# A change to a kernel

A Trainium2 kernel in Tile for eight cores. Each change is traced through the code before it is run; then its result is given, and at the end why.

## The inputs

From the reference program:

~~~python
kernel_name = 'mk_xattn_ffn_d1_seqx_r4_7722c1'
~~~

The reference program's inputs, by name, type and shape, before any split over the cores:

~~~text
x: bfloat16 [32, 128, 256]
ctx_512: bfloat16 [32, 128, 128]
L0_xattn_Wq: bfloat16 [256, 256]
L0_xattn_bq: bfloat16 [256]
L0_xattn_Wk: bfloat16 [128, 256]
L0_xattn_bk: bfloat16 [256]
L0_xattn_Wv: bfloat16 [128, 256]
L0_xattn_bv: bfloat16 [256]
L0_xattn_Wo: bfloat16 [256, 256]
L0_xattn_bo: bfloat16 [256]
L0_ffn_router_w: bfloat16 [256, 8]
L0_ffn_router_b: bfloat16 [8]
L0_ffn_routed_w1: bfloat16 [8, 256, 128]
L0_ffn_routed_w3: bfloat16 [8, 256, 128]
L0_ffn_routed_w2: bfloat16 [8, 128, 256]
L0_ffn_shared_w1: bfloat16 [2, 256, 128]
L0_ffn_shared_w3: bfloat16 [2, 256, 128]
L0_ffn_shared_w2: bfloat16 [2, 128, 256]
~~~

## The kernel

This version passes the check below.

~~~python
import concourse.bass as bass
import concourse.tile as tile
from concourse import mybir
from concourse.libnrt import PhysicalAddress, get_dma_mask_from_physical, logical_to_physical_core_id
from concourse.masks import make_identity
class Plan:
    def __init__(self):
        self.t = {}
    def key(self, name):
        return name if isinstance(name, str) else ".".join(str(x) for p in name for x in (p if isinstance(p, tuple) else (p,)))
    def add(self, name, fn):
        self.t[self.key(name)] = fn
    def fn(self, name):
        return self.t.get(self.key(name))
ORDER = """
st1.0 wu.0 st1.1 ctt ag1.1 ag1.0 wu.2 ctv wu.1 ep1.0 st1.2 pw1.0 kp.1 ag1.2 st1.3 kp.0 bqf ln1.1 bkp ln1.0
kv.1.0 ag1.3 lt.0 ep1.1 kv.0.0 pw1.1 kv.1.1 xv.0 vp.0 vp.1 ln1.3 ln1.2 lq.0.0 kv.0.1 lq.0.1 qv.0.0 qv.0.1 xb.2
lt.1 sc.0.0 xv.1 xb.1 vv.1 ex.0.0 sc.0.2 xb.0 ex.0.1 vv.0 lq.1.0 ex.0.3 xb.3 sc.1.0 qv.1.0 ex.0.2 sc.1.2
ex.1.0 lq.1.1 av.0.0 ex.1.2 qv.1.1 av.0.2 ex.1.3 sc.3.2 rc.0 ex.1.1 om.0 sc.2.0 ex.3.2 sc.2.2 ex.2.1 ot.0
ex.2.0 av.1.0 ov.0 ex.2.3 sc.3.0 ex.2.2 av.1.2 ex.3.0 rd.0 rc.1 ex.3.1 wo.0 om.1 ex.3.3 ot.1 st2.0 av.3.0 tbl
ov.1 av.3.2 ag2.0 ep2.0 rd.1 pw2.0 rc.3 wo.1 na.0 av.2.0 st2.1 av.2.2 ag2.1 nt.0 ep2.1 pw2.1 nv.0 rc.2 up.0.8
na.1 om.2 nt.1 om.3 si.0.8 ot.2 nv.1 ot.3 ov.2 rl.0 mu.0.8 ov.3 wo.2 lg.0 mx.0 wo.3 st2.2 d.0 up.0.1 th.0
ag2.2 mi.0 gt.0 oh.0 ep2.2 st2.3 om2.0 up.0.0 si.0.1 gp.0 ag2.3 pw2.2 ep2.3 mu.0.1 gtr.0 pw2.3 si.0.0 na.2
up.0.3 gTv.0 na.3 gw.0 nt.2 mu.0.0 si.0.3 nt.3 nv.2 dn.0.8 mu.0.3 nv.3 up.2.1 ck0 rl.2 ck1 up.1.3 si.2.1 lg.2
mx.2 up.1.0 si.1.3 mi.2 d.2 up.1.8 oh.2 th.2 si.1.0 mu.1.3 gbe.0 gt.2 up.0.2 si.1.8 mu.1.0 om2.2 ckm up.1.1
si.0.2 mu.1.8 gp.2 gtr.2 mu.2.1 dn.1.8 mu.0.2 gTv.2 up.2.8 si.1.1 ckv gw.2 up.3.3 mu.1.1 si.2.8 up.1.2 mu.2.8
si.3.3 up.2.2 mu.3.3 si.1.2 up.2.3 mu.1.2 si.2.2 sg.1.3 up.2.0 sg.1.1 si.2.3 sg.0.0 dn.1.1 sg.0.2 gbe.2 si.2.0
sg.0.3 dn.0.2 sg.1.2 mu.2.3 dn.0.3 dn.1.2 mu.2.2 dn.1.3 sg.1.0 mu.2.0 dn.1.0 sg.0.1 dn.0.0 rc0.1.0 dn.0.1
dn.2.8 up.3.2 rc0.0.0 up.3.8 si.3.2 up.3.0 si.3.8 sg.2.0 guard sg.2.1 dn.2.0 si.3.0 send.0 sg.2.2 dn.2.1
sg.2.3 mu.3.2 dn.2.3 up.3.1 sg.3.2 mu.3.8 mu.3.0 si.3.1 dn.3.8 dn.3.2 sg.3.0 sg.3.3 dn.2.2 mu.3.1 dn.3.3
rc0.2.0 dn.3.0 sg.3.1 dn.3.1 send.1 rc0.3.128 rc0.3.0 send.2
"""
NCORE = 8
F32 = mybir.dt.float32
BF = mybir.dt.bfloat16
FP = mybir.dt.float16
U32 = mybir.dt.uint32
I32 = mybir.dt.int32
ACT = mybir.ActivationFunctionType
ALU = mybir.AluOpType
ET = mybir.EngineType
NH = 16
DK = 16
EPS = 1e-5
MODE = ("AAAAA", "AAAAA", "AAAAA", "AAAAA")
OV_A = (3,)
NA_A = ()
NV_A = (3,)
def input_shard_spec():
    rows = (("core_a", "core_b", "hbm"), None, None)
    return {"x": rows, "ctx_512": rows}
def kernel(tc: tile.TileContext, ins: dict, outs: list) -> None:
    nc = tc.nc
    out = outs[0]
    x_d, ctx_d = ins["x"], ins["ctx_512"]
    V, S, G, T, SP = nc.vector, nc.scalar, nc.gpsimd, nc.tensor, nc.sync
    with (
        tc.sbuf_pool(name="const", bufs=1) as cp,
        tc.sbuf_pool(name="work", bufs=1) as wk,
        tc.sbuf_pool(name="ring", bufs=4) as rg,
        tc.tile_pool(name="dram", bufs=1, space=bass.MemoryType.DRAM) as dp,
        tc.tile_pool(name="ps_s", bufs=6, space=bass.MemoryType.PSUM) as ps_s,
        tc.tile_pool(name="ps_a", bufs=1, space=bass.MemoryType.PSUM) as ps_a,
    ):
        xs = cp.tile([128, 4, 256], BF, name="xs")
        cs = cp.tile([128, 4, 128], BF, name="cs")
        wq = cp.tile([128, 2, 256], BF, name="wq")
        wkk = cp.tile([128, 256], BF, name="wkk")
        wv = cp.tile([128, 256], BF, name="wv")
        wo = cp.tile([128, 2, 256], BF, name="wo")
        rw = cp.tile([128, 2, 8], BF, name="rw")
        w1 = cp.tile([128, 10, 2, 128], BF, name="w1")
        w3 = cp.tile([128, 10, 2, 128], BF, name="w3")
        w2 = cp.tile([128, 10, 256], BF, name="w2")
        rb = cp.tile([128, 8], BF, name="rb")
        bqk = cp.tile([128, 2, 2], BF, name="bqk")
        bqf = cp.tile([128, 2, 2], F32, name="bqf")
        bvo = cp.tile([128, 2, 256], BF, name="bvo")
        xb = cp.tile([128, 4, 256], FP, name="xb")
        lands = [cp.tile([128, NCORE, n, 256], BF, name="land%d" % i) for i, n in enumerate((2, 1, 1))]
        res = cp.tile([128, 4, 256], BF, name="res")
        idb = cp.tile([128, 128], BF, name="idb")
        idf = cp.tile([128, 128], FP, name="idf")
        ones = cp.tile([128, 128], BF, name="ones")
        vaug = cp.tile([128, 4, NH, DK + 1], FP, name="vaug")
        mhalf = cp.tile([128, 4], F32, name="mhalf")
        ckt = [cp.tile([128, 4 * NH], (F32, BF)[i], name="ckt%d" % i) for i in range(2)]
        low = cp.tile([1, 1], I32, name="low")
        slows = {n: cp.tile([128, 2, 128], BF, name="slow" + n) for n in ("s", "h", "hg", "m", "mg")}
        smx = cp.tile([128, 4], F32, name="smx")
        snm = cp.tile([128, 4], F32, name="snm")
        sE = cp.tile([128, 4, 128], BF, name="sE")
        iot = cp.tile([128, 8], U32, name="iot")
        par = cp.tile([128, 2], F32, name="par")
        bkp = cp.tile([128, 2], F32, name="bkp")
        pi = cp.tile([128, 1], I32, name="pi")
        pj = cp.tile([128, 1], I32, name="pj")
        actd = cp.tile([128, 2], F32, name="actd")
        ctT = wk.tile([128, 4, 128], BF, name="ctT")
        ke = [wk.tile([128, 2, 512], FP, name="ke%d" % p) for p in range(2)]
        qT = wk.tile([128, 4, 2, 128], FP, name="qT")
        rza = wk.tile([128, 4, NH], F32, name="rza")
        xn2T = wk.tile([128, 2, 512], FP, name="xn2T")
        gb = wk.tile([128, 8, 512], FP, name="gb")
        acc2 = [ps_a.tile([128, 2, 256], F32, name="acc%d" % i) for i in range(2)]
        acc = [acc2[b % 2][:, b // 2, :] for b in range(4)]
        xr = x_d.rearrange("b p d -> p b d")
        def wview(n):
            return ins[n].rearrange("e (p k) h -> p e k h", k=2)
        ALL = {ET.PE, ET.Activation, ET.DVE, ET.Pool, ET.SP}
        def front():
            SP.dma_start(out=xs[:, 0:2, :], in_=xr[:, 0:2, :])
            S.dma_start(out=cs[:], in_=ctx_d.rearrange("b p d -> (b p) d").rearrange("(p j) d -> p j d", j=4))
            V.memset(ones[:, 0:128], 1.0)
            make_identity(nc, idb[:])
            V.memset(rb[:].bitcast(F32), 0.0)
            SP.dma_start(out=xs[:, 2:4, :], in_=xr[:, 2:4, :])
            S.dma_start(out=wkk[:], in_=ins["L0_xattn_Wk"][:, :])
            SP.dma_start(out=wq[:], in_=ins["L0_xattn_Wq"].rearrange("(p k) n -> p k n", k=2))
            with nc.allow_non_contiguous_dma(reason="biases, one element per partition"):
                for i, n in enumerate(("bq", "bk")):
                    S.dma_start(out=bqk[:, i, :], in_=ins["L0_xattn_" + n].rearrange("(m p) -> p m", p=128))
            SP.dma_start(out=wv[:], in_=ins["L0_xattn_Wv"][:, :])
            SP.dma_start(out=bvo[:, 0, :], in_=ins["L0_xattn_bv"][:].unsqueeze(0).to_broadcast([128, 256]))
            SP.dma_start(out=bvo[:, 1, :], in_=ins["L0_xattn_bo"][:].unsqueeze(0).to_broadcast([128, 256]))
            SP.dma_start(out=wo[:], in_=ins["L0_xattn_Wo"].rearrange("(p k) n -> p k n", k=2))
            SP.dma_start(out=rb[0:1, :], in_=ins["L0_ffn_router_b"][:].unsqueeze(0))
            SP.dma_start(out=rw[:], in_=ins["L0_ffn_router_w"].rearrange("(p k) e -> p k e", k=2))
            SP.dma_start(out=w1[:, 8:10], in_=wview("L0_ffn_shared_w1"))
            SP.dma_start(out=w3[:, 8:10], in_=wview("L0_ffn_shared_w3"))
            SP.dma_start(out=w2[:, 8:10], in_=ins["L0_ffn_shared_w2"].rearrange("e p d -> p e d"))
            SP.dma_start(out=w1[:, 0:8], in_=wview("L0_ffn_routed_w1"))
            SP.dma_start(out=w3[:, 0:8], in_=wview("L0_ffn_routed_w3"))
            SP.dma_start(out=w2[:, 0:8], in_=ins["L0_ffn_routed_w2"].rearrange("e p d -> p e d"))
            S.activation(actd[:], ones[:, 0:2], ACT.Exp, scale=0.0)
            wm = ps_s.tile([128, 512], F32, name="wm", tag="s")
            for _ in range(5):
                T.matmul(wm[:], lhsT=ones[:, 0:128], rhs=ones[:, 0:1].to_broadcast([128, 512]), start=True, stop=True)
            V.memset(mhalf[:], -0.5)
            V.memset(vaug[:, :, :, DK:DK + 1], 1.0)
            G.iota(pi[:], pattern=[[1, 1]], base=0, channel_multiplier=1)
            V.tensor_scalar(pj[:], pi[:], 4, 1, op0=ALU.logical_shift_right, op1=ALU.bitwise_and)
            G.iota(iot[:], pattern=[[1, 8]], base=0, channel_multiplier=0, allow_small_or_imprecise_dtypes=True)
            V.tensor_copy(idf[:], idb[:])
            V.tensor_copy(par[:, 1:2], pj[:])
            V.tensor_scalar(par[:, 0:1], par[:, 1:2], -1.0, 1.0, op0=ALU.mult, op1=ALU.add)
        P = Plan()
        D = {}
        slow = {}
        def ps(tag, key, shape, dt=F32):
            if slow:
                n = shape[1] if len(shape) == 2 else shape[1] * shape[2] if len(shape) == 3 else shape[1] * shape[2] * shape[3]
                v = slow["ps"][0:shape[0], :]
                v = (v if dt == F32 else v.bitcast(dt))[:, 0:n]
                if len(shape) == 3:
                    v = v.rearrange("p (a b) -> p a b", b=shape[2])
                if len(shape) == 4:
                    v = v.rearrange("p (a b c) -> p a b c", b=shape[2], c=shape[3])
                D[key] = v
                return v
            D[key] = ps_s.tile(shape, dt, name=key[0] if isinstance(key, tuple) else key, tag=tag)
            return D[key]
        def ring(name, bufs):
            return slow[name] if slow else rg.tile([128, 2, 128], BF, name=name, bufs=bufs)
        def add(name, eng, dur, deps, fn, **kw):
            P.add(name, fn)
        C = 0.0008
        mv1 = [wk.tile([128, 2, 2], F32, name="mv1%d" % h) for h in range(2)]
        ve1 = [wk.tile([128, 2], F32, name="ve1%d" % h) for h in range(2)]
        rs1 = [wk.tile([128, 2], F32, name="rs1%d" % h) for h in range(2)]
        xn1 = [wk.tile([128, 2, 256], FP, name="xn1%d" % h) for h in range(2)]
        xT1 = [wk.tile([128, 2, 256], FP, name="xT1%d" % h) for h in range(2)]
        st1 = [wk.tile([128, 6], F32, name="st1%d" % b) for b in range(4)]
        def t_ln1(h):
            mv, ve, rs, xn, xT = mv1[h], ve1[h], rs1[h], xn1[h], xT1[h]
            for j in range(2):
                b = 2 * h + j
                add(("st1", b), "V", 0.335, [], lambda b=b: V.bn_stats(st1[b][:], xs[:, b, :]), ready=(2.47, 3.5)[h])
                add(("ag1", b), "V", 0.075, [("st1", b)], lambda b=b, j=j: V.bn_aggr(mv[:, j, :], st1[b][:]))
            add(("ep1", h), "V", 0.07, [("ag1", 2 * h), ("ag1", 2 * h + 1)], lambda: V.tensor_scalar(ve[:], mv[:, :, 1], EPS, None, op0=ALU.add))
            add(("pw1", h), "G", 0.664, [("ep1", h)], lambda: G.tensor_tensor(rs[:], ve[:], mhalf[:, 0:2], op=ALU.pow))
            for j in range(2):
                b = 2 * h + j
                e = "G" if b == 3 else "V"
                add(("ln1", b), e, 1.19 if e == "G" else 0.256, [("pw1", h)], lambda b=b, j=j, e=e: (G if e == "G" else V).tensor_scalar(
                    xn[:, j, :], xs[:, b, :], mv[:, j, 0:1], rs[:, j:j + 1], op0=ALU.subtract, op1=ALU.mult))
            def lt():
                px = ps("s", ("px", h), [128, 2, 2, 128], FP)
                for k in range(2):
                    for j in range(2):
                        T.transpose(px[:, k, j, :], xn[:, j, k::2], idf[:])
            add(("lt", h), "P", 512 * C, [("ln1", 2 * h), ("ln1", 2 * h + 1)], lt, alloc=[("s", ("px", h))])
            add(("xv", h), "V", 0.331, [("lt", h)], lambda: V.tensor_copy(xT[:], D["px", h][:].rearrange("p k j t -> p k (j t)")), uses=[("px", h)])
            for m in range(2):
                tag = "s"
                def lq(m=m, tag=tag):
                    pq = ps(tag, ("pq", h, m), [128, 2, 128])
                    for k in range(2):
                        T.matmul(pq[:], lhsT=wq[:, k, m * 128:(m + 1) * 128], rhs=xT[:, k, :], start=k == 0, stop=k == 1)
                e = "A" if h == 0 else "V"
                add(("lq", h, m), "P", 768 * C, [("xv", h)], lq, alloc=[(tag, ("pq", h, m))])
                add(("qv", h, m), e, 0.36 if e == "A" else 0.39, [("lq", h, m), "bqf"],
                    lambda m=m, e=e: addp(S if e == "A" else V, qT[:, 2 * h:2 * h + 2, m, :], D["pq", h, m][:], bqf[:, 0, m:m + 1]), uses=[("pq", h, m)])
        def addp(eng, dst, src, b):
            if eng is S:
                S.activation(dst, src, ACT.Identity, bias=b)
            else:
                eng.tensor_scalar(dst, src, b, None, op0=ALU.add)
        def cpy(eng, dst, src):
            if eng is S:
                S.copy(dst, src)
            else:
                eng.tensor_copy(dst, src)
        for i in range(3):
            def wu(i=i):
                w = ps("s", ("wu", i), [128, 512])
                T.matmul(w[:], lhsT=ones[:, 0:128], rhs=ones[:, 0:1].to_broadcast([128, 512]), start=True, stop=True)
            add(("wu", i), "P", 0.427, [], wu, alloc=[("s", ("wu", i))], bonus=-100.0 - i)
        add("bqf", "G", 0.12, [], lambda: G.tensor_copy(bqf[:], bqk[:]), ready=5.0, bonus=30.0)
        add("bkp", "G", 0.12, ["bqf"], lambda: G.tensor_scalar(bkp[:], par[:], bqf[:, 1, 1:2], None, op0=ALU.mult), bonus=30.0)
        def ctt():
            pt = ps("s", "pt", [128, 4, 128], BF)
            for j in range(4):
                T.transpose(pt[:, j, :], cs[:, j, :], idb[:])
        add("ctt", "P", 512 * C, [], ctt, alloc=[("s", "pt")], ready=3.0)
        add("ctv", "V", 0.331, ["ctt"], lambda: V.tensor_copy(
            ctT[:].rearrange("d b (j q) -> d b j q", j=4), D["pt"][:].rearrange("d j (b q) -> d b j q", b=4)), uses=["pt"])
        for m in range(2):
            def kp(m=m):
                pk = ps("s", ("pk", m), [128, 512])
                T.matmul(pk[:], lhsT=wkk[:, m * 128:(m + 1) * 128], rhs=ctT[:].rearrange("p b t -> p (b t)"), start=True, stop=True)
            def kv(m, c0, c1):
                for p in range(2):
                    if m == 0:
                        V.tensor_scalar(ke[p][:, m, c0:c1], D["pk", m][:, c0:c1], bqf[:, 1, m:m + 1], par[:, p:p + 1], op0=ALU.add, op1=ALU.mult)
                    else:
                        S.activation(ke[p][:, m, c0:c1], D["pk", m][:, c0:c1], ACT.Identity, bias=bkp[:, p:p + 1], scale=par[:, p:p + 1])
            add(("kp", m), "P", 0.6, ["ctv"], kp, alloc=[("s", ("pk", m))])
            e = "VA"[m]
            add(("kv", m, 0), e, (0.64, 0.69)[m], [("kp", m), "bqf" if m == 0 else "bkp"], lambda m=m, kv=kv: kv(m, 0, 128), uses=[("pk", m)], bonus=20.0)
            add(("kv", m, 1), e, (1.17, 1.12)[m], [("kp", m), "bqf" if m == 0 else "bkp"], lambda m=m, kv=kv: kv(m, 128, 512), uses=[("pk", m)])
        t_ln1(0)
        t_ln1(1)
        for h in range(2):
            tag = "s"
            def vp(h=h, tag=tag):
                pv = ps(tag, ("pv", h), [128, 2, 256])
                for j in range(2):
                    T.matmul(pv[:, j, :], lhsT=ctT[:, 2 * h + j, :], rhs=wv[:], start=True, stop=True)
            add(("vp", h), "P", 1024 * C * 0.7, ["ctv"], vp, alloc=[(tag, ("pv", h))], ready=6.5)
            add(("vv", h), "V", 0.6, [("vp", h)], lambda h=h: V.tensor_tensor(
                vaug[:, 2 * h:2 * h + 2, :, 0:DK], D["pv", h][:].rearrange("p b (h d) -> p b h d", d=DK),
                bvo[:, 0, :].rearrange("p (h d) -> p h d", d=DK).unsqueeze(1).to_broadcast([128, 2, NH, DK]), op=ALU.add), uses=[("pv", h)])
        ET_ = {}
        for b in range(4):
            add(("xb", b), "G", 0.62, [], lambda b=b: G.tensor_tensor(xb[:, b, :], xs[:, b, :], bvo[:, 1, :], op=ALU.add), ready=6.0)
        for h in range(2):
            add(("rd", h), "P", 0.3, [("xb", h), ("xb", h + 2)], lambda h=h: T.matmul(
                acc2[h][:], lhsT=idf[:], rhs=xb[:, h::2, :], start=True, stop=False, skip_group_check=True), banks=[h])
        on_ = [wk.tile([128, NH, DK], FP, name="on%d" % b) for b in range(4)]
        oT_ = [wk.tile([128, 2, 128], FP, name="oT%d" % b) for b in range(4)]
        st2 = [wk.tile([128, 6], F32, name="st2%d" % b) for b in range(4)]
        mv2 = [wk.tile([128, 2], F32, name="mv2%d" % b) for b in range(4)]
        ve2 = [wk.tile([128, 1], F32, name="ve2%d" % b) for b in range(4)]
        rs2 = [wk.tile([128, 1], F32, name="rs2%d" % b) for b in range(4)]
        xn2 = [wk.tile([128, 256], FP, name="xn2%d" % b) for b in range(4)]
        et_ = [[wk.tile([128, 2, 2, 128], BF, name="et%d%d" % (b, g)) for g in range(4)] for b in range(4)]
        def t_att(b):
            h = b // 2
            for g0 in (0, 2):
                def sc(g0=g0):
                    pss = [ps("s", ("sc", b, g0 + i), [128, 2, 2, 128]) for i in range(2)]
                    for m in range(2):
                        for p in range(2):
                            for i in range(2):
                                r = slice(32 * (g0 + i), 32 * (g0 + i) + 32)
                                T.matmul(pss[i][:, m, p, :], lhsT=ke[p][r, m, b * 128:(b + 1) * 128], rhs=qT[r, b, m, :], start=True, stop=True, skip_group_check=True)
                add(("sc", b, g0), "P", 0.4, [("kv", 0, min(b, 1)), ("kv", 1, min(b, 1)), ("qv", h, 0), ("qv", h, 1)], sc,
                    alloc=[("s", ("sc", b, g0 + i)) for i in range(2)], bonus=20.0 - 2 * b)
                for g in (g0, g0 + 1):
                    add(("ex", b, g), "A", 0.478, [("sc", b, g0)], lambda g=g: S.activation(et_[b][g][:], D["sc", b, g][:], ACT.Exp, scale=0.25),
                        uses=[("sc", b, g)], bonus=30.0 - 4 * b - g)
                def av(g0=g0):
                    if g0 == 0:
                        ps("s", ("po", b), [128, NH, DK + 1])
                    for g in (g0, g0 + 1):
                        for m in range(2):
                            for p in range(2):
                                hd = m * 8 + 2 * g + p
                                T.matmul(D["po", b][:, hd, :], lhsT=et_[b][g][:, m, p, :], rhs=vaug[:, b, hd, :], start=True, stop=True, skip_group_check=True)
                add(("av", b, g0), "P", 0.35, [("ex", b, g0), ("ex", b, g0 + 1), ("vv", h), ("av", b, 0) if g0 else None], av,
                    alloc=[("s", ("po", b))] if g0 == 0 else [], uses=[("po", b)] if g0 else [])
            add(("rc", b), "V", 0.165, [("av", b, 2)], lambda: V.reciprocal(rza[:, b, :], D["po", b][:, :, DK]), uses=[("po", b)])
            add(("om", b), "V", 0.335, [("rc", b)], lambda: V.tensor_tensor(
                on_[b][:], D["po", b][:, :, 0:DK], rza[:, b, :].unsqueeze(2).to_broadcast([128, NH, DK]), op=ALU.mult), uses=[("po", b)])
            def tr(key, src):
                p = ps("s", key, [128, 2, 128], FP)
                for k in range(2):
                    T.transpose(p[:, k, :], src[:, k::2], idf[:])
            add(("ot", b), "P", 256 * C, [("om", b)], lambda: tr(("pot", b), on_[b][:].rearrange("p h d -> p (h d)")), alloc=[("s", ("pot", b))])
            e, d = ("A", 0.264) if b in OV_A else ("V", 0.198)
            add(("ov", b), e, d, [("ot", b)], lambda e=e: cpy(S if e == "A" else V, oT_[b][:], D["pot", b][:]), uses=[("pot", b)])
            def wout():
                for k in range(2):
                    T.matmul(acc[b], lhsT=oT_[b][:, k, :], rhs=wo[:, k, :], start=False, stop=k == 1, skip_group_check=True)
            bk = [b % 2]
            add(("wo", b), "P", 512 * C, [("ov", b), ("rd", b % 2)], wout, banks=bk)
            add(("st2", b), "V", 0.335, [("wo", b)], lambda: V.bn_stats(st2[b][:], acc[b]), banks=bk)
            add(("ag2", b), "V", 0.075, [("st2", b)], lambda: V.bn_aggr(mv2[b][:], st2[b][:]))
            add(("ep2", b), "V", 0.07, [("ag2", b)], lambda: V.tensor_scalar(ve2[b][:], mv2[b][:, 1:2], EPS, None, op0=ALU.add))
            add(("pw2", b), "G", 0.505, [("ep2", b)], lambda: G.tensor_tensor(rs2[b][:], ve2[b][:], mhalf[:, 0:1], op=ALU.pow))
            if b in NA_A:
                add(("nm", b), "V", 0.08, [("pw2", b)], lambda: V.scalar_tensor_tensor(
                    ve2[b][:], mv2[b][:, 0:1], -1.0, rs2[b][:], op0=ALU.mult, op1=ALU.mult))
                add(("na", b), "A", 0.36, [("nm", b)], lambda: S.activation(
                    xn2[b][:], acc[b], ACT.Identity, bias=ve2[b][:, 0:1], scale=rs2[b][:, 0:1]), banks=bk)
            else:
                add(("na", b), "V", 0.452, [("pw2", b)], lambda: V.tensor_scalar(
                    xn2[b][:], acc[b], mv2[b][:, 0:1], rs2[b][:, 0:1], op0=ALU.subtract, op1=ALU.mult), banks=bk)
            e, d = ("A", 0.264) if b in NV_A else ("V", 0.198)
            add(("nt", b), "P", 256 * C, [("na", b)], lambda: tr(("px2", b), xn2[b]), alloc=[("s", ("px2", b))])
            add(("nv", b), e, d, [("nt", b)], lambda e=e: cpy(S if e == "A" else V, xn2T[:, :, b * 128:(b + 1) * 128], D["px2", b][:]), uses=[("px2", b)])
        for b in range(4):
            t_att(b)
        rzf = rza[:].rearrange("p b h -> p (b h)")
        add("ck0", "V", 0.12, [("rc", b) for b in range(4)], lambda: V.tensor_scalar(ckt[0][:], rzf, 2.0 ** -60, None, op0=ALU.is_ge), bonus=3.0)
        add("ck1", "V", 0.13, ["ck0"], lambda: V.scalar_tensor_tensor(ckt[1][:], rzf, 2.0 ** 60, ckt[0][:], op0=ALU.is_le, op1=ALU.mult), bonus=3.0)
        def ckm():
            p = ps("s", "ck", [1, 4 * NH])
            T.matmul(p[:], lhsT=ones[:, 0:1], rhs=ckt[1][:], start=True, stop=True)
        add("ckm", "P", 0.1, ["ck1"], ckm, alloc=[("s", "ck")], bonus=3.0)
        add("ckv", "V", 0.14, ["ckm"], lambda: V.tensor_reduce(low[:], D["ck"][:], axis=mybir.AxisListType.X, op=ALU.min), uses=["ck"], bonus=3.0)
        def exact():
            state = {k: D[k] for k in D}
            slow.update(slows)
            slow["ps"] = ps_s.tile([128, 512], F32, name="slowps", tag="s")
            cn = list(cnt)
            cnt[:] = [0] * 4
            def run(n):
                f = P.fn(n)
                if f:
                    f()
            run(("rd", 0)), run(("rd", 1))
            for b in range(4):
                for g in range(4):
                    sc = slow["ps"][:].rearrange("p (m a k) -> p m a k", m=2, a=2)
                    r = slice(32 * g, 32 * g + 32)
                    for m in range(2):
                        for p in range(2):
                            T.matmul(sc[:, m, p, :], lhsT=qT[r, b, m, :], rhs=ke[p][r, m, b * 128:(b + 1) * 128], start=True, stop=True, skip_group_check=True)
                    sj = slow["ps"][:].rearrange("p (j k) -> p j k", j=4)
                    V.tensor_reduce(smx[:], sj, axis=mybir.AxisListType.X, op=ALU.max)
                    V.tensor_scalar(snm[:], smx[:], -0.25, None, op0=ALU.mult)
                    for j in range(4):
                        S.activation(sE[:, j, :], sj[:, j, :], ACT.Exp, bias=snm[:, j:j + 1], scale=0.25)
                    st = slow["ps"][:].bitcast(BF)[:, 0:512].rearrange("p (j k) -> p j k", j=4)
                    for j in range(4):
                        T.transpose(st[:, j, :], sE[:, j, :], idb[:])
                    V.tensor_copy(et_[b][g][:].rearrange("p m a q -> p (m a) q"), st)
                for n in (("av", b, 0), ("av", b, 2), ("rc", b), ("om", b), ("ot", b), ("ov", b), ("wo", b), ("st2", b), ("ag2", b), ("ep2", b), ("pw2", b), ("nm", b), ("na", b), ("nt", b), ("nv", b)):
                    run(n)
            for lo in (0, 2):
                for n in ("rl", "lg", "mx", "mi", "d", "th", "oh", "gt", "om2", "gp", "gtr", "gTv", "gw", "gbe"):
                    run((n, lo))
            for b in range(4):
                for e in (8, 0, 1, 2, 3):
                    for n in ("up", "si", "h3", "hg", "mu", "sg", "dn"):
                        run((n, (b, e)))
            run(("rc0", 0, 0)), run(("rc0", 1, 0))
            for b in (2, 3):
                V.memset(xn2T[:, :, b * 128:(b + 1) * 128], 0.0)
            slow.clear()
            cnt[:] = cn
            D.clear()
            D.update(state)
            for u, past in under_way.items():
                copied = MODE[u[0]][(8, 0, 1, 2, 3).index(u[1])] in "CD"
                if not past >= ({"si", "h3"} if copied else {"mu"}):
                    V.memset(D["pp", u][:], 0.0)
                for n in "sh" if "mu" not in past else "m":
                    if (n, u) in D:
                        V.memset(D[n, u][:], 0.0)
        def guard():
            v = nc.values_load(low[0:1, 0:1], min_val=0, max_val=128)
            with tc.If(v != 128):
                exact()
        add("guard", "V", 0.1, ["ckv", ("gbe", 2), ("rc0", 0, 0), ("rc0", 1, 0)] + [("nv", b) for b in range(4)], guard)
        def t_router(lo):
            n = 2
            nm = "rt%d" % lo
            lg = wk.tile([128, n, 8], F32, name=nm + "lg")
            mx = wk.tile([128, n, 8], F32, name=nm + "mx")
            ix = wk.tile([128, n, 8], U32, name=nm + "ix")
            d = wk.tile([128, n, 1], F32, name=nm + "d")
            th = wk.tile([128, n, 1], F32, name=nm + "th")
            oh = wk.tile([128, n, 2, 8], F32, name=nm + "oh")
            gt = wk.tile([128, n, 2], F32, name=nm + "gt")
            gT = wk.tile([8, n, 128], FP, name=nm + "gT")
            gts = wk.tile([128, n, 8], FP, name=nm + "gts")
            def rl():
                pl = ps("s", ("pl", lo), [128, n, 8])
                for j in range(n):
                    T.matmul(pl[:, j, :], lhsT=ones[:, 0:128], rhs=rb[:], start=True, stop=False, skip_group_check=True)
                    for k in range(2):
                        T.matmul(pl[:, j, :], lhsT=xn2T[:, k, (lo + j) * 128:(lo + j + 1) * 128], rhs=rw[:, k, :], start=False, stop=k == 1, skip_group_check=True)
            add(("rl", lo), "P", 0.2, [("nv", lo), ("nv", lo + 1)], rl, alloc=[("s", ("pl", lo))])
            add(("lg", lo), "V", 0.081, [("rl", lo)], lambda: V.tensor_copy(lg[:], D["pl", lo][:]), uses=[("pl", lo)])
            add(("mx", lo), "V", 0.155, [("lg", lo)], lambda: [V.max(out=mx[:, j, :], in_=lg[:, j, :]) for j in range(n)])
            add(("mi", lo), "V", 0.155, [("mx", lo)], lambda: [V.max_index(ix[:, j, :], mx[:, j, :], lg[:, j, :]) for j in range(n)])
            add(("d", lo), "G", 0.147, [("mx", lo)], lambda: G.tensor_tensor(d[:], mx[:, :, 0:1], mx[:, :, 1:2], op=ALU.subtract))
            add(("th", lo), "A", 0.095, [("d", lo)], lambda: S.activation(th[:], d[:], ACT.Tanh, scale=0.5))
            add(("oh", lo), "V", 0.1, [("mi", lo)], lambda: V.tensor_tensor(
                oh[:], iot[:].unsqueeze(1).unsqueeze(1).to_broadcast([128, n, 2, 8]), ix[:, :, 0:2].unsqueeze(3).to_broadcast([128, n, 2, 8]), op=ALU.is_equal))
            add(("gt", lo), "G", 0.31, [("th", lo)], lambda: (
                G.tensor_scalar(gt[:, :, 0:1], th[:], 0.5, 0.5, op0=ALU.mult, op1=ALU.add),
                G.tensor_scalar(gt[:, :, 1:2], th[:], -0.5, 0.5, op0=ALU.mult, op1=ALU.add)))
            add(("om2", lo), "G", 0.195, [("gt", lo), ("oh", lo)], lambda: G.tensor_tensor(oh[:], oh[:], gt[:].unsqueeze(3).to_broadcast([128, n, 2, 8]), op=ALU.mult))
            add(("gp", lo), "G", 0.175, [("om2", lo)], lambda: G.tensor_tensor(gts[:], oh[:, :, 0, :], oh[:, :, 1, :], op=ALU.add))
            def gtr():
                p = ps("s", ("pgt", lo), [8, n, 128], FP)
                for j in range(n):
                    T.transpose(p[:, j, :], gts[:, j, :], idf[:])
            add(("gtr", lo), "P", 256 * C, [("gp", lo)], gtr, alloc=[("s", ("pgt", lo))])
            add(("gTv", lo), "A", 0.264, [("gtr", lo)], lambda: S.copy(gT[:], D["pgt", lo][:]), uses=[("pgt", lo)])
            gv = gb[:, :, lo * 128:(lo + n) * 128]
            gd = dp.tile([8, n * 128], FP, name=nm + "gd")
            add(("gw", lo), "S", 0.4, [("gTv", lo)], lambda: SP.dma_start(out=gd[:, :], in_=gT[:].rearrange("e n t -> e (n t)")))
            add(("gbe", lo), "S", 1.6, [("gw", lo)], lambda: SP.dma_start(out=gv, in_=gd[:, :].unsqueeze(0).to_broadcast([128, 8, n * 128])))
        t_router(0)
        t_router(2)
        cnt = [0] * 4
        downs = [[], [], [], []]
        under_way = {}
        def t_unit(b, es, bonus, mode):
            u = (b, es[0])
            gated = es[0] < 8
            r0 = b // 2 * 2
            hs = slice(b * 128, b * 128 + 128)
            def past(n):
                if not slow:
                    under_way.setdefault(u, set()).add(n)
            def up():
                past("up")
                pp = ps("s", ("pp", u), [128, 2, 2, 128])
                for a, wt in ((0, w1), (1, w3)):
                    for i, e in enumerate(es):
                        for k in range(2):
                            T.matmul(pp[:, a, i, :], lhsT=wt[:, e, k, :], rhs=xn2T[:, k, hs], start=k == 0, stop=k == 1, skip_group_check=True)
            def silu():
                past("si")
                D["s", u] = ring("s", 10)
                S.activation(D["s", u][:], D["pp", u][:, 0], ACT.Silu)
            def h3():
                past("h3")
                D["h", u] = ring("h", 10)
                S.copy(D["h", u][:], D["pp", u][:, 1])
            def h3g():
                t = ring("hg", 10)
                G.tensor_tensor(t[:], D["h", u][:], gb[:, es[0]:es[-1] + 1:4, hs], op=ALU.mult)
                D["h", u] = t
            def mul():
                past("mu")
                D["m", u] = ring("m", 12)
                V.tensor_tensor(D["m", u][:], D["s", u][:], D["h", u][:] if mode in "CD" else D["pp", u][:, 1], op=ALU.mult)
            def sgm():
                t = ring("mg", 10)
                (G if mode == "B" else V).tensor_tensor(t[:], D["m", u][:], gb[:, es[0]:es[-1] + 1:4, hs], op=ALU.mult)
                D["m", u] = t
            def down():
                if not slow:
                    del under_way[u]
                for i, e in enumerate(es):
                    cnt[b] += 1
                    T.matmul(acc[b], lhsT=D["m", u][:, i, :], rhs=w2[:, e, :], start=False, stop=cnt[b] == 10, skip_group_check=True)
            add(("up", u), "P", 0.5, [("nv", b)], up, alloc=[("s", ("pp", u))], bonus=bonus)
            add(("si", u), "A", 0.264, [("up", u), "tbl"], silu, uses=[("pp", u)], bonus=bonus)
            h = None
            if mode in "CD":
                add(("h3", u), "A", 0.264, [("up", u)], h3, uses=[("pp", u)], bonus=bonus)
                h = ("h3", u)
            if mode == "D" and gated:
                add(("hg", u), "G", 0.64, [("h3", u), ("gbe", r0)], h3g, bonus=bonus)
                h = ("hg", u)
            add(("mu", u), "V", 0.202 if h else 0.335, [("si", u), h], mul, uses=[] if h else [("pp", u)], bonus=bonus)
            last = ("mu", u)
            if gated and mode != "D":
                add(("sg", u), "G" if mode == "B" else "V", 0.64 if mode == "B" else 0.202, [("mu", u), ("gbe", r0)], sgm, bonus=bonus)
                last = ("sg", u)
            add(("dn", u), "P", 0.265, [last, ("na", b)], down, banks=[b % 2], bonus=bonus)
            downs[b].append(("dn", u))
        for b in range(4):
            for i, es in enumerate(((8, 9), (0, 4), (1, 5), (2, 6), (3, 7))):
                t_unit(b, es, (9.0, 6.0, 3.0, 0.0)[b] - 0.3 * i, MODE[b][i])
        add("tbl", "A", 1.38, [("ex", 3, g) for g in range(4)] + [("ex", b, 3) for b in range(3)], lambda: S.activation(actd[:], ones[:, 0:2], ACT.Silu, scale=0.0), bonus=50.0)
        def rc(name, eng, b, c0, c1, bonus):
            add((name, b, c0), eng, 0.05 + (c1 - c0) * 0.00104, downs[b], lambda: cpy(S if eng == "A" else V, res[:, b, c0:c1], acc[b][:, c0:c1]),
                banks=[b % 2], bonus=bonus)
        rc("rc0", "A", 0, 0, 256, 1.0)
        rc("rc0", "V", 1, 0, 256, 1.0)
        rc("rc0", "V", 2, 0, 256, 0.0)
        rc("rc0", "A", 3, 0, 128, 0.0)
        rc("rc0", "V", 3, 128, 256, 0.0)
        add(("send", 0), "G", 3.5, ["guard", ("rc0", 0, 0), ("rc0", 1, 0)], lambda: send(0, 0, 2), after=[("gbe", 2)], bonus=-100.0)
        add(("send", 1), "G", 2.0, [("rc0", 2, 0), ("send", 0)], lambda: send(1, 2, 1), bonus=-100.0)
        add(("send", 2), "G", 2.0, [("rc0", 3, 0), ("rc0", 3, 128), ("send", 1)], lambda: send(2, 3, 1), bonus=-100.0)
        outr = out.rearrange("(r b) p d -> p b r d", b=4)
        def send(i, lo, n):
            recv = cc.sems[i]
            for arm in tc.SwitchCoreId([ET.Pool, ET.SP], n=256):
                rank = arm.logical % NCORE
                root = arm.logical - rank
                me = arm.pa.phys
                if rank == 0:
                    total = 0
                    for r in range(1, NCORE):
                        src = logical_to_physical_core_id(root + r, arm.node_id_4, trn_type="TRN2")
                        total += bin(get_dma_mask_from_physical(src, me)).count("1")
                    if i == 0:
                        cc.wait_entry_barrier(synchronizes=[t[:] for t in lands])
                    SP.dma_start(outr[:, lo:lo + n, 0, :], res[:, lo:lo + n, :])
                    cc.wait_inc(recv, total, acquire=[lands[i][:]])
                    for j in range(lo, lo + n):
                        SP.dma_start(outr[:, j, 1:, :], lands[i][:, 1:, j - lo, :])
                else:
                    dst = logical_to_physical_core_id(root, arm.node_id_4, trn_type="TRN2")
                    pa = PhysicalAddress.from_phys(dst, node_id=arm.node_id_4)
                    cc.remote_dma(
                        lands[i][:, rank], res[:, lo:lo + n, :], remote_sem=recv,
                        pid=pa.pnc, routing_id=pa.rid, dma_engine_mask=get_dma_mask_from_physical(me, dst),
                    )
        with tc.collective(replica_groups=[list(range(NCORE))], shared_outs=[t[:] for t in lands], sems=3) as cc:
            with tc.manual_schedule(engines=ALL):
                front()
                for name in ORDER.split():
                    P.fn(name)()
~~~

## The check

Each version is built for the chip and then run in the instruction-level simulator with its race detector on. The run must end, and the outputs must be finite and agree with the reference within bounds. A version can fail by a data race, a semaphore race, a deadlock, NaN or inf, wrong values, a read of memory that it has not written, or a refusal by the build. The simulator fills memory that was never written with NaN and refuses most reads of bytes that still belong to an earlier tile. Tile gives a tile its slot at its first write; tiles of one tag take their slots in the order in which the code first writes them, while other ready work may be reordered; a deadlock over slots is found when the kernel is built.

## Change 1, to the kernel above

~~~diff
--- before.py
+++ after.py
@@ -13,22 +13,22 @@
     def fn(self, name):
         return self.t.get(self.key(name))
 ORDER = """
-st1.0 wu.0 st1.1 ctt ag1.1 ag1.0 wu.2 ctv wu.1 ep1.0 st1.2 pw1.0 kp.1 ag1.2 st1.3 kp.0 bqf ln1.1 bkp ln1.0
-kv.1.0 ag1.3 lt.0 ep1.1 kv.0.0 pw1.1 kv.1.1 xv.0 vp.0 vp.1 ln1.3 ln1.2 lq.0.0 kv.0.1 lq.0.1 qv.0.0 qv.0.1 xb.2
-lt.1 sc.0.0 xv.1 xb.1 vv.1 ex.0.0 sc.0.2 xb.0 ex.0.1 vv.0 lq.1.0 ex.0.3 xb.3 sc.1.0 qv.1.0 ex.0.2 sc.1.2
-ex.1.0 lq.1.1 av.0.0 ex.1.2 qv.1.1 av.0.2 ex.1.3 sc.3.2 rc.0 ex.1.1 om.0 sc.2.0 ex.3.2 sc.2.2 ex.2.1 ot.0
-ex.2.0 av.1.0 ov.0 ex.2.3 sc.3.0 ex.2.2 av.1.2 ex.3.0 rd.0 rc.1 ex.3.1 wo.0 om.1 ex.3.3 ot.1 st2.0 av.3.0 tbl
-ov.1 av.3.2 ag2.0 ep2.0 rd.1 pw2.0 rc.3 wo.1 na.0 av.2.0 st2.1 av.2.2 ag2.1 nt.0 ep2.1 pw2.1 nv.0 rc.2 up.0.8
-na.1 om.2 nt.1 om.3 si.0.8 ot.2 nv.1 ot.3 ov.2 rl.0 mu.0.8 ov.3 wo.2 lg.0 mx.0 wo.3 st2.2 d.0 up.0.1 th.0
-ag2.2 mi.0 gt.0 oh.0 ep2.2 st2.3 om2.0 up.0.0 si.0.1 gp.0 ag2.3 pw2.2 ep2.3 mu.0.1 gtr.0 pw2.3 si.0.0 na.2
-up.0.3 gTv.0 na.3 gw.0 nt.2 mu.0.0 si.0.3 nt.3 nv.2 dn.0.8 mu.0.3 nv.3 up.2.1 ck0 rl.2 ck1 up.1.3 si.2.1 lg.2
-mx.2 up.1.0 si.1.3 mi.2 d.2 up.1.8 oh.2 th.2 si.1.0 mu.1.3 gbe.0 gt.2 up.0.2 si.1.8 mu.1.0 om2.2 ckm up.1.1
-si.0.2 mu.1.8 gp.2 gtr.2 mu.2.1 dn.1.8 mu.0.2 gTv.2 up.2.8 si.1.1 ckv gw.2 up.3.3 mu.1.1 si.2.8 up.1.2 mu.2.8
-si.3.3 up.2.2 mu.3.3 si.1.2 up.2.3 mu.1.2 si.2.2 sg.1.3 up.2.0 sg.1.1 si.2.3 sg.0.0 dn.1.1 sg.0.2 gbe.2 si.2.0
-sg.0.3 dn.0.2 sg.1.2 mu.2.3 dn.0.3 dn.1.2 mu.2.2 dn.1.3 sg.1.0 mu.2.0 dn.1.0 sg.0.1 dn.0.0 rc0.1.0 dn.0.1
-dn.2.8 up.3.2 rc0.0.0 up.3.8 si.3.2 up.3.0 si.3.8 sg.2.0 guard sg.2.1 dn.2.0 si.3.0 send.0 sg.2.2 dn.2.1
-sg.2.3 mu.3.2 dn.2.3 up.3.1 sg.3.2 mu.3.8 mu.3.0 si.3.1 dn.3.8 dn.3.2 sg.3.0 sg.3.3 dn.2.2 mu.3.1 dn.3.3
-rc0.2.0 dn.3.0 sg.3.1 dn.3.1 send.1 rc0.3.128 rc0.3.0 send.2
+st1.0 wu.0 st1.1 ctt ag1.0 st1.3 wu.2 ctv wu.1 ag1.3 ag1.1 kp.1 ep1.0 st1.2 pw1.0 kp.0 ag1.2 ep1.1 bqf ln1.1
+bkp pw1.1 ln1.0 kv.1.0 kv.0.0 lt.0 xb.2 kv.1.1 vp.0 xv.0 vp.1 ln1.2 ln1.3 lq.0.1 vv.0 lq.0.0 qv.0.1 vv.1
+qv.0.0 xb.1 lt.1 kv.0.1 sc.0.2 xb.0 sc.0.0 ex.0.2 xb.3 rd.0 ex.0.1 xv.1 sc.1.2 ex.0.0 rd.1 lq.1.1 ex.1.2
+lq.1.0 qv.1.1 ex.1.3 sc.1.0 qv.1.0 ex.0.3 av.0.0 sc.2.2 ex.1.1 av.0.2 ex.1.0 sc.2.0 rc.0 ex.2.3 av.1.0 om.0
+ex.2.0 av.1.2 ot.0 ex.2.1 sc.3.2 ov.0 rc.1 ex.2.2 wo.0 om.1 sc.3.0 ex.3.3 st2.0 ot.1 av.2.0 ex.3.1 ov.1 av.2.2
+ag2.0 ex.3.0 ep2.0 wo.1 pw2.0 rc.2 ex.3.2 av.3.0 st2.1 tbl av.3.2 ag2.1 ep2.1 na.0 pw2.1 om.2 nt.0 na.1 ot.2
+ov.2 nt.1 nv.0 wo.2 nv.1 rc.3 rl.0 st2.2 up.1.3 om.3 ag2.2 ot.3 ep2.2 lg.0 si.1.3 pw2.2 up.1.1 mx.0 ov.3 mi.0
+d.0 oh.0 na.2 th.0 wo.3 gt.0 si.1.1 mu.1.3 nt.2 om2.0 st2.3 up.1.0 gp.0 nv.2 gtr.0 ag2.3 si.1.0 up.2.8 ep2.3
+mu.1.1 gTv.0 pw2.3 up.2.3 mu.1.0 si.2.8 gw.0 up.1.2 na.3 si.2.3 si.1.2 mu.2.3 nt.3 up.2.0 nv.3 mu.1.2 si.2.0
+mu.2.8 rl.2 up.3.8 lg.2 mx.2 up.0.3 si.3.8 mi.2 d.2 up.0.0 th.2 gbe.0 mu.3.8 si.0.3 gt.2 oh.2 up.3.2 mu.2.0
+om2.2 si.0.0 mu.0.3 gp.2 up.1.8 mu.0.0 si.3.2 gtr.2 mu.3.2 up.0.2 gTv.2 ck0 si.1.8 ck1 up.0.1 gw.2 si.0.2 ck2
+mu.1.8 up.0.8 ckb mu.0.2 si.0.1 dn.1.8 mu.0.1 si.0.8 up.3.3 ckw sg.1.1 up.2.1 sg.0.0 si.3.3 sg.0.2 dn.1.1
+sg.1.3 si.2.1 dn.0.0 mu.0.8 dn.0.2 gbe.2 mu.2.1 dn.1.3 sg.1.0 dn.0.8 sg.1.2 dn.1.0 sg.0.1 sg.0.3 dn.1.2 ck3
+dn.0.1 rc0.1.0 dn.0.3 mu.3.3 up.2.2 rc0.0.0 up.3.1 send.0 si.2.2 ckm dn.2.8 si.3.1 ckv up.3.0 mu.2.2 mu.3.1
+dn.3.8 si.3.0 sg.2.3 sg.2.1 dn.2.3 sg.3.2 sg.2.2 dn.2.1 sg.2.0 dn.2.2 sg.3.3 ckl dn.2.0 dn.3.2 rc0.2.0 dn.3.3
+sg.3.1 send.1 mu.3.0 dn.3.1 sg.3.0 dn.3.0 rc0.3.128 rc0.3.0 send.2
 """
 NCORE = 8
 F32 = mybir.dt.float32
@@ -84,9 +84,11 @@
         ones = cp.tile([128, 128], BF, name="ones")
         vaug = cp.tile([128, 4, NH, DK + 1], FP, name="vaug")
         mhalf = cp.tile([128, 4], F32, name="mhalf")
-        ckt = [cp.tile([128, 4 * NH], (F32, BF)[i], name="ckt%d" % i) for i in range(2)]
+        ckt = [cp.tile([128, 4 * NH], F32, name="ckt%d" % i) for i in range(2)]
+        ok = cp.tile([128, 2], BF, name="ok")
+        oks = cp.tile([128, NCORE, 2], BF, name="oks")
+        okm = cp.tile([128, 1], BF, name="okm")
         low = cp.tile([1, 1], I32, name="low")
-        slows = {n: cp.tile([128, 2, 128], BF, name="slow" + n) for n in ("s", "h", "hg", "m", "mg")}
         smx = cp.tile([128, 4], F32, name="smx")
         snm = cp.tile([128, 4], F32, name="snm")
         sE = cp.tile([128, 4, 128], BF, name="sE")
@@ -146,22 +148,9 @@
             V.tensor_scalar(par[:, 0:1], par[:, 1:2], -1.0, 1.0, op0=ALU.mult, op1=ALU.add)
         P = Plan()
         D = {}
-        slow = {}
         def ps(tag, key, shape, dt=F32):
-            if slow:
-                n = shape[1] if len(shape) == 2 else shape[1] * shape[2] if len(shape) == 3 else shape[1] * shape[2] * shape[3]
-                v = slow["ps"][0:shape[0], :]
-                v = (v if dt == F32 else v.bitcast(dt))[:, 0:n]
-                if len(shape) == 3:
-                    v = v.rearrange("p (a b) -> p a b", b=shape[2])
-                if len(shape) == 4:
-                    v = v.rearrange("p (a b c) -> p a b c", b=shape[2], c=shape[3])
-                D[key] = v
-                return v
             D[key] = ps_s.tile(shape, dt, name=key[0] if isinstance(key, tuple) else key, tag=tag)
             return D[key]
-        def ring(name, bufs):
-            return slow[name] if slow else rg.tile([128, 2, 128], BF, name=name, bufs=bufs)
         def add(name, eng, dur, deps, fn, **kw):
             P.add(name, fn)
         C = 0.0008
@@ -323,42 +312,48 @@
         for b in range(4):
             t_att(b)
         rzf = rza[:].rearrange("p b h -> p (b h)")
+        MIN = dict(axis=mybir.AxisListType.X, op=ALU.min)
         add("ck0", "V", 0.12, [("rc", b) for b in range(4)], lambda: V.tensor_scalar(ckt[0][:], rzf, 2.0 ** -60, None, op0=ALU.is_ge), bonus=3.0)
         add("ck1", "V", 0.13, ["ck0"], lambda: V.scalar_tensor_tensor(ckt[1][:], rzf, 2.0 ** 60, ckt[0][:], op0=ALU.is_le, op1=ALU.mult), bonus=3.0)
+        add("ck2", "V", 0.13, ["ck1"], lambda: V.tensor_reduce(ok[:], ckt[1][:].rearrange("p (a b) -> p a b", a=2), **MIN), bonus=3.0)
+        def ckb():
+            cc.remote_dma_broadcast_einops(oks[:], ok[:], remote_sem=cc.sems[3], repeat="R p f -> S p R f")
+        add("ckb", "G", 1.0, ["ck2"], ckb)
+        add("ckw", "G", 0.2, ["ckb", ("gp", 2)], lambda: cc.wait_inc(cc.sems[3], 16, acquire=[oks[:]]))
+        add("ck3", "V", 0.13, ["ckw"], lambda: V.tensor_reduce(okm[:], oks[:].rearrange("p r f -> p (r f)"), **MIN))
         def ckm():
-            p = ps("s", "ck", [1, 4 * NH])
-            T.matmul(p[:], lhsT=ones[:, 0:1], rhs=ckt[1][:], start=True, stop=True)
-        add("ckm", "P", 0.1, ["ck1"], ckm, alloc=[("s", "ck")], bonus=3.0)
-        add("ckv", "V", 0.14, ["ckm"], lambda: V.tensor_reduce(low[:], D["ck"][:], axis=mybir.AxisListType.X, op=ALU.min), uses=["ck"], bonus=3.0)
+            p = ps("s", "ck", [1, 1])
+            T.matmul(p[:], lhsT=okm[:], rhs=ones[:, 0:1], start=True, stop=True)
+        add("ckm", "P", 0.1, ["ck3"], ckm, alloc=[("s", "ck")])
+        add("ckv", "V", 0.08, ["ckm"], lambda: V.tensor_copy(low[:], D["ck"][:]), uses=["ck"])
+        def ckl():
+            D["low"] = nc.values_load(low[0:1, 0:1], min_val=0, max_val=128)
+        add("ckl", "V", 0.35, ["ckv"], ckl)
         def exact():
-            state = {k: D[k] for k in D}
-            slow.update(slows)
-            slow["ps"] = ps_s.tile([128, 512], F32, name="slowps", tag="s")
-            cn = list(cnt)
-            cnt[:] = [0] * 4
             def run(n):
                 f = P.fn(n)
                 if f:
                     f()
+            cnt[:] = [0] * 4
             run(("rd", 0)), run(("rd", 1))
             for b in range(4):
                 for g in range(4):
-                    sc = slow["ps"][:].rearrange("p (m a k) -> p m a k", m=2, a=2)
+                    s = ps("s", "exact", [128, 2, 2, 128])
                     r = slice(32 * g, 32 * g + 32)
                     for m in range(2):
                         for p in range(2):
-                            T.matmul(sc[:, m, p, :], lhsT=qT[r, b, m, :], rhs=ke[p][r, m, b * 128:(b + 1) * 128], start=True, stop=True, skip_group_check=True)
-                    sj = slow["ps"][:].rearrange("p (j k) -> p j k", j=4)
-                    V.tensor_reduce(smx[:], sj, axis=mybir.AxisListType.X, op=ALU.max)
+                            T.matmul(s[:, m, p, :], lhsT=qT[r, b, m, :], rhs=ke[p][r, m, b * 128:(b + 1) * 128], start=True, stop=True, skip_group_check=True)
+                    V.tensor_reduce(smx[:], s[:].rearrange("p m a k -> p (m a) k"), axis=mybir.AxisListType.X, op=ALU.max)
                     V.tensor_scalar(snm[:], smx[:], -0.25, None, op0=ALU.mult)
                     for j in range(4):
-                        S.activation(sE[:, j, :], sj[:, j, :], ACT.Exp, bias=snm[:, j:j + 1], scale=0.25)
-                    st = slow["ps"][:].bitcast(BF)[:, 0:512].rearrange("p (j k) -> p j k", j=4)
+                        S.activation(sE[:, j, :], s[:, j // 2, j % 2, :], ACT.Exp, bias=snm[:, j:j + 1], scale=0.25)
+                    t = ps("s", "exactT", [128, 4, 128], BF)
                     for j in range(4):
-                        T.transpose(st[:, j, :], sE[:, j, :], idb[:])
-                    V.tensor_copy(et_[b][g][:].rearrange("p m a q -> p (m a) q"), st)
-                for n in (("av", b, 0), ("av", b, 2), ("rc", b), ("om", b), ("ot", b), ("ov", b), ("wo", b), ("st2", b), ("ag2", b), ("ep2", b), ("pw2", b), ("nm", b), ("na", b), ("nt", b), ("nv", b)):
-                    run(n)
+                        T.transpose(t[:, j, :], sE[:, j, :], idb[:])
+                    V.tensor_copy(et_[b][g][:].rearrange("p m a q -> p (m a) q"), t[:])
+                for n in ("av.0", "av.2", "rc", "om", "ot", "ov", "wo", "st2", "ag2", "ep2", "pw2", "nm", "na", "nt", "nv"):
+                    n = n.split(".")
+                    run((n[0], b) + tuple(int(i) for i in n[1:]))
             for lo in (0, 2):
                 for n in ("rl", "lg", "mx", "mi", "d", "th", "oh", "gt", "om2", "gp", "gtr", "gTv", "gw", "gbe"):
                     run((n, lo))
@@ -366,25 +361,9 @@
                 for e in (8, 0, 1, 2, 3):
                     for n in ("up", "si", "h3", "hg", "mu", "sg", "dn"):
                         run((n, (b, e)))
-            run(("rc0", 0, 0)), run(("rc0", 1, 0))
-            for b in (2, 3):
-                V.memset(xn2T[:, :, b * 128:(b + 1) * 128], 0.0)
-            slow.clear()
-            cnt[:] = cn
-            D.clear()
-            D.update(state)
-            for u, past in under_way.items():
-                copied = MODE[u[0]][(8, 0, 1, 2, 3).index(u[1])] in "CD"
-                if not past >= ({"si", "h3"} if copied else {"mu"}):
-                    V.memset(D["pp", u][:], 0.0)
-                for n in "sh" if "mu" not in past else "m":
-                    if (n, u) in D:
-                        V.memset(D[n, u][:], 0.0)
-        def guard():
-            v = nc.values_load(low[0:1, 0:1], min_val=0, max_val=128)
-            with tc.If(v != 128):
-                exact()
-        add("guard", "V", 0.1, ["ckv", ("gbe", 2), ("rc0", 0, 0), ("rc0", 1, 0)] + [("nv", b) for b in range(4)], guard)
+            for n in P.t:
+                if n[0:3] == "rc0" or n[0] == "rc0":
+                    run(n)
         def t_router(lo):
             n = 2
             nm = "rt%d" % lo
@@ -430,45 +409,35 @@
         t_router(2)
         cnt = [0] * 4
         downs = [[], [], [], []]
-        under_way = {}
         def t_unit(b, es, bonus, mode):
             u = (b, es[0])
             gated = es[0] < 8
             r0 = b // 2 * 2
             hs = slice(b * 128, b * 128 + 128)
-            def past(n):
-                if not slow:
-                    under_way.setdefault(u, set()).add(n)
             def up():
-                past("up")
                 pp = ps("s", ("pp", u), [128, 2, 2, 128])
                 for a, wt in ((0, w1), (1, w3)):
                     for i, e in enumerate(es):
                         for k in range(2):
                             T.matmul(pp[:, a, i, :], lhsT=wt[:, e, k, :], rhs=xn2T[:, k, hs], start=k == 0, stop=k == 1, skip_group_check=True)
             def silu():
-                past("si")
-                D["s", u] = ring("s", 10)
+                D["s", u] = rg.tile([128, 2, 128], BF, name="s", bufs=20)
                 S.activation(D["s", u][:], D["pp", u][:, 0], ACT.Silu)
             def h3():
-                past("h3")
-                D["h", u] = ring("h", 10)
+                D["h", u] = rg.tile([128, 2, 128], BF, name="h", bufs=20)
                 S.copy(D["h", u][:], D["pp", u][:, 1])
             def h3g():
-                t = ring("hg", 10)
+                t = rg.tile([128, 2, 128], BF, name="hg", bufs=20)
                 G.tensor_tensor(t[:], D["h", u][:], gb[:, es[0]:es[-1] + 1:4, hs], op=ALU.mult)
                 D["h", u] = t
             def mul():
-                past("mu")
-                D["m", u] = ring("m", 12)
+                D["m", u] = rg.tile([128, 2, 128], BF, name="m", bufs=20)
                 V.tensor_tensor(D["m", u][:], D["s", u][:], D["h", u][:] if mode in "CD" else D["pp", u][:, 1], op=ALU.mult)
             def sgm():
-                t = ring("mg", 10)
+                t = rg.tile([128, 2, 128], BF, name="mg", bufs=20)
                 (G if mode == "B" else V).tensor_tensor(t[:], D["m", u][:], gb[:, es[0]:es[-1] + 1:4, hs], op=ALU.mult)
                 D["m", u] = t
             def down():
-                if not slow:
-                    del under_way[u]
                 for i, e in enumerate(es):
                     cnt[b] += 1
                     T.matmul(acc[b], lhsT=D["m", u][:, i, :], rhs=w2[:, e, :], start=False, stop=cnt[b] == 10, skip_group_check=True)
@@ -500,11 +469,11 @@
         rc("rc0", "V", 2, 0, 256, 0.0)
         rc("rc0", "A", 3, 0, 128, 0.0)
         rc("rc0", "V", 3, 128, 256, 0.0)
-        add(("send", 0), "G", 3.5, ["guard", ("rc0", 0, 0), ("rc0", 1, 0)], lambda: send(0, 0, 2), after=[("gbe", 2)], bonus=-100.0)
-        add(("send", 1), "G", 2.0, [("rc0", 2, 0), ("send", 0)], lambda: send(1, 2, 1), bonus=-100.0)
-        add(("send", 2), "G", 2.0, [("rc0", 3, 0), ("rc0", 3, 128), ("send", 1)], lambda: send(2, 3, 1), bonus=-100.0)
+        add(("send", 0), "G", 3.5, ["ckw", ("rc0", 0, 0), ("rc0", 1, 0)], lambda: send(cc, 0, 0, 2), after=[("gbe", 2)], bonus=-100.0)
+        add(("send", 1), "G", 2.0, [("rc0", 2, 0), ("send", 0)], lambda: send(cc, 1, 2, 1), bonus=-100.0)
+        add(("send", 2), "G", 2.0, [("rc0", 3, 0), ("rc0", 3, 128), ("send", 1), "ckl"], lambda: send(cc, 2, 3, 1), bonus=-100.0)
         outr = out.rearrange("(r b) p d -> p b r d", b=4)
-        def send(i, lo, n):
+        def send(cc, i, lo, n):
             recv = cc.sems[i]
             for arm in tc.SwitchCoreId([ET.Pool, ET.SP], n=256):
                 rank = arm.logical % NCORE
@@ -528,8 +497,14 @@
                         lands[i][:, rank], res[:, lo:lo + n, :], remote_sem=recv,
                         pid=pa.pnc, routing_id=pa.rid, dma_engine_mask=get_dma_mask_from_physical(me, dst),
                     )
-        with tc.collective(replica_groups=[list(range(NCORE))], shared_outs=[t[:] for t in lands], sems=3) as cc:
+        with tc.collective(replica_groups=[list(range(NCORE))], shared_outs=[t[:] for t in lands] + [oks[:]], sems=4) as cc:
             with tc.manual_schedule(engines=ALL):
                 front()
                 for name in ORDER.split():
                     P.fn(name)()
+        with tc.If(D["low"] != 128):
+            with tc.collective(replica_groups=[list(range(NCORE))], shared_outs=[t[:] for t in lands], sems=3) as c2:
+                with tc.manual_schedule(engines=ALL):
+                    exact()
+                    for i, lo, n in ((0, 0, 2), (1, 2, 1), (2, 3, 1)):
+                        send(c2, i, lo, n)
~~~

### Trace

1. The diff, hunk by hunk.
- ORDER: new issue order; `guard` goes; `ck2 ckb ckw ck3 ckl` come in. It touches PSUM tag "s" (6 slots) and the two acc banks.
- Tiles: `ckt` both F32; new `ok` [128,2], `oks` [128,8,2], `okm` [128,1], all BF; `slows` goes.
- `ps` and `ring` lose the slow path.
- Check chain: min, broadcast to all cores on `cc.sems[3]`, wait for 16, min, matmul, copy, register load.
- `exact` takes fresh PSUM tiles "exact" and "exactT", and ends with every `rc0`.
- `t_unit`: `under_way` goes; ring tags s, h, hg, m, mg get bufs=20.
- `send` takes the collective as a parameter; `send.0` follows `ckw`.
- Four semaphores, `oks` shared; a second collective under `tc.If(D["low"] != 128)`.

2. PSUM slots. Can the new order want a seventh tile of tag "s"? Opening: `ctt` 1, `wu.2` 2, both gone after `ctv`; `kp.1 kp.0` 2, `lt.0` 3, `kv.1.1` back to 2, `vp.0` 3, `xv.0` 2, `vp.1` 3, `lq.0.1` 4, `vv.0` 3, `lq.0.0` 4, then down to pk0 alone. `lt.1` 2, `kv.0.1` 1, `sc.0.2` 3, `sc.0.0` 5, two exps 3, `xv.1` 2, `sc.1.2` 4. Middle: `av.0.0` makes 3, `sc.2.2` 5, `ex.1.1` and `ex.1.0` 3, `sc.2.0` 5, `ex.2.3` 4, `av.1.0` 5 (po0, sc22, sc20, sc21, po1), `om.0` 4. Later `sc.3.2` 5, `sc.3.0` 4, `av.2.0` 5. In the FFN the count stays at 4 or below, as at `up.2.8` (pp1.1, pp1.0, pgt0, pp2.8). At `ckm` the live ones are pp2.2 and pp3.1, so 3. The maximum is 5 of 6; with two acc banks the total is 8 banks. No slot cycle.

3. Reads before writes in the new order. `rd.0` needs xb.0 and xb.2: `xb.2 ... xb.0 ex.0.2 xb.3 rd.0`. `rd.1` needs xb.1 and xb.3, both earlier. `sc.0.2` needs columns 0:128 of ke, and `kv.1.0 kv.0.0` precede; `sc.1.2` follows `kv.0.1` and `kv.1.1`. `av.3.2` follows ex.3.2 and ex.3.3. `sc.2.2` follows `qv.1.1` and `qv.1.0`. `up.3.8` follows `nv.3`. `sg.1.1` follows `gbe.0`; the first block 2/3 gate, `sg.2.3`, follows `gbe.2`. `ck0` reads all of rza and stands after rc.0 to rc.3.

4. Accumulation. Does each block get five downs before its copy? Block 1: 8, 1, 3, 0, 2, then `rc0.1.0`. Block 0: 0, 2, 8, 1, 3, then `rc0.0.0`. Block 2: 8, 3, 1, 2, 0, then `rc0.2.0`. Block 3: 8, 2, 3, 1, 0, then `rc0.3.*`. Each down adds 2, so `cnt[b] == 10` falls on the fifth. `rd.0` with start=True is the only clear of bank 0 and covers both of its blocks; the Trainium skill says a first_mm clears bits over the whole bank, and no later start=True enters that bank in the main path.

5. The check chain's values. `ckt[1]` [128,64] viewed as [128,2,32] reduces to `ok` [128,2]. The entries are 0.0 or 1.0, exact in bf16. Is a bf16 output of tensor_reduce refused as low precision? The op is min, which sums nothing; whether the builder tests that is not shown. `oks` [128,8,2] is viewed as [128,16] and reduced to `okm` [128,1]. `lhsT=okm[:]` [128,1] and `rhs=ones[:, 0:1]` give [1,1], 128.0 when all pass; VectorE reads fp32 from PSUM and writes int32. The bound max_val=128 holds.

6. The broadcast. Who fills `oks` before `ck3`? `repeat="R p f -> S p R f"` writes rank R's [128,2] into slot R of every core. `ckw` waits for 16 with `acquire=[oks[:]]`, which ties `ck3` to the wait. Is 16 the right sum? `send` counts one increment per engine in a DMA mask; 8 sources at 2 engines each give 16, though the helper's body is not printed. A sender increments `sems[3]` only here, and `send` uses 0 to 2, so no other increment can meet that wait.

7. Entry. Can a peer write `oks` before its owner has entered the collective? `oks[:]` is added to `shared_outs`, the same declaration that covers `lands`, whose senders call no barrier themselves in `send`. The root still calls `wait_entry_barrier` for lands at i == 0. How the helper combines that with the broadcast's own entry wait is in unseen lines; nothing printed conflicts.

8. Circular waits across cores. `ckb` precedes `ckw` on every core and, apart from its entry wait, depends only on local work, so each core sends before it waits. `ckw` follows `gp.2`, and Pool work after it in the main path is the sends and the register load of `ckl`; modes are all "A", so no gating runs on Pool. `sg`, on VectorE, depends on `gbe` through SP, whose sources come before `ckw`. No cycle arises.

9. Space. `s`, `m` and `mg` go from 10+12+10 to 60 buffers of 512 bytes: growth of 14 KiB, less 2.5 KiB for `slows`. Lands are 16 KiB, weights about 18 KiB, gb 8 KiB; the whole stays well under 208 KiB.

10. `exact` by names. Keys in `P.t` are strings, so `n[0:3] == "rc0"` picks the five copies and `run(n)` finds them. "av.0" splits to ("av", b, 0), key "av.b.0". "nm", "h3" and "hg" are absent and skipped. `cnt[:] = [0] * 4` precedes the downs. PSUM live tiles: s and t in the score loop, then one or two. `acc` restarts through `rd`. xb, ke, qT and vaug are not overwritten in the main path.

11. The second collective. May cores disagree on the branch? Every core reduces the same 16 flags per partition from all ranks, so all load the same `low`. `send(c2, ...)` uses `c2.sems` 0 to 2 of three. `D["low"]` is loaded by `ckl` before the `If`, as `guard` loaded it earlier. With ordinary inputs the value is 128 and the body is skipped; the first collective's result then stands. Does a taken branch race on `lands`? The root's reads and the new entry barrier concern the same tiles, and `wait_entry_barrier(synchronizes=...)` is called again on c2.

12. Removed guards. `guard` held the sends behind the check; `send.0` now leaves before the verdict. Its result is replaced under the `If` on all cores alike, so the earlier order is not needed.

13. Weighing. No certain fault is found. The riskiest new access is the remote write of `oks`, closed by `cc.wait_inc(cc.sems[3], 16, acquire=[oks[:]])` with `oks` in `shared_outs`; the count 16 and the collective under `tc.If` rest partly on unseen helpers. The version is expected to pass; if it does not, a semaphore fault or a build refusal would be likeliest.

Verdict before the run: it passes the check (chance of passing: 69 in 100).

### Result

The version passed the check.

## Why change 1 passed

A near version deadlocked:

~~~text
concourse.bass_interp.DeadlockException: Deadlock detected!
Tile m_843 (needed by I-844, InstTensorTensor from kernel.py::435) is waiting for a slot of tag 'm' (without tag= or offset=, a tile's tag is its name) of pool 'ring' (bufs=12); all of that tag's slots are held by m_625, m_659, m_672, m_691, m_706, m_710, m_756, m_772, m_777, m_789, m_796, m_837.
If the tiles on a line above must be live at the same time, raise bufs= for their tag or give some of them another tag.
Core 0, ins I-858, InstTensorTensor from kernel.py::438 deadlocked waiting for instruction I-844, InstTensorTensor from kernel.py::435 to start in instruction I-858
[cut]
~~~

From that version to this one:

~~~diff
--- before.py
+++ after.py
@@ -422,18 +422,18 @@
                             T.matmul(pp[:, a, i, :], lhsT=wt[:, e, k, :], rhs=xn2T[:, k, hs], start=k == 0, stop=k == 1, skip_group_check=True)
             def silu():
-                D["s", u] = rg.tile([128, 2, 128], BF, name="s", bufs=10)
+                D["s", u] = rg.tile([128, 2, 128], BF, name="s", bufs=20)
                 S.activation(D["s", u][:], D["pp", u][:, 0], ACT.Silu)
             def h3():
-                D["h", u] = rg.tile([128, 2, 128], BF, name="h", bufs=10)
+                D["h", u] = rg.tile([128, 2, 128], BF, name="h", bufs=20)
                 S.copy(D["h", u][:], D["pp", u][:, 1])
             def h3g():
-                t = rg.tile([128, 2, 128], BF, name="hg", bufs=10)
+                t = rg.tile([128, 2, 128], BF, name="hg", bufs=20)
                 G.tensor_tensor(t[:], D["h", u][:], gb[:, es[0]:es[-1] + 1:4, hs], op=ALU.mult)
                 D["h", u] = t
             def mul():
-                D["m", u] = rg.tile([128, 2, 128], BF, name="m", bufs=12)
+                D["m", u] = rg.tile([128, 2, 128], BF, name="m", bufs=20)
                 V.tensor_tensor(D["m", u][:], D["s", u][:], D["h", u][:] if mode in "CD" else D["pp", u][:, 1], op=ALU.mult)
             def sgm():
-                t = rg.tile([128, 2, 128], BF, name="mg", bufs=10)
+                t = rg.tile([128, 2, 128], BF, name="mg", bufs=20)
                 (G if mode == "B" else V).tensor_tensor(t[:], D["m", u][:], gb[:, es[0]:es[-1] + 1:4, hs], op=ALU.mult)
                 D["m", u] = t
~~~

The riskiest point is slot supply in pool `ring`. The new `ORDER` issues fourteen `mu` before the first gate `sg.1.1`. An `m` tile is held until its `sg`, or for e = 8 its `dn`, has read it.

The near version had `bufs=12`. Its twelve holders fit `mu` 1.3, 1.1, 1.0, 2.3, 1.2, 2.8, 3.8, 2.0, 0.3, 0.0, 3.2 and 0.2. `dn.1.8` had freed the slot of 1.8, so m_843 is likely `mu.0.1`. Ten of the holders wait for gates on VectorE behind I-844, and I-858, likely `sg.1.1`, is reported waiting for I-844. The other two, 2.8 and 3.8, wait for `dn.2.8` and `dn.3.8`, which come later on TensorE behind downs that need gated tiles. Nothing can free a slot.

The differing line that decides it is `name="m", bufs=20`. Four blocks times five units write 20 `m` tiles on the main path, so none ever needs a freed slot. `s` likewise has 20 tiles for 20 slots, and `mg` 16 for 20. The rule comes from the message: a tile needs a free slot of its tag. `exact` allocates again only after the main path, one unit at a time; its taken branch is not run as far as the output shows.

On a chip. No chip run of this version is shown, and a pass in the simulator leaves that open.

The trace in hindsight. The forecast was right, but its reasons missed the real risk. Step 9 weighed the larger rings only in bytes, and step 8 ended "No cycle arises" without counting ring slots. Fourteen `mu` precede the first `sg`, so that conclusion depended on `bufs=20`, which no step tested. Step 2's PSUM count, five of six at most, recounts correctly.

Step 3 misquotes the order as "xb.0 ex.0.2 xb.3 rd.0"; the code has `xb.0 sc.0.0 ex.0.2 xb.3 rd.0`.

Steps 6 and 8 treat `ckw` as a wait in its own right. The `cc.wait_inc` call only declares the coming count and holds no engine; it is the later read of `oks`, here `ck3` on VectorE, that waits.

Steps 6 and 7 rested on unseen helpers. Each sender adds 2, so 16 holds, and the pass settles in the simulator the entry, the bf16 min and the build of the collective under `tc.If`.

To carry over. When a reorder moves producers ahead of consumers on one engine, count the tiles of each ring tag still live when the first consumer on that engine comes, less those that other engines can release, and compare with `bufs=`, as well as the bytes.
